# A change to a kernel

A Trainium2 kernel in raw Bass. Each change is traced through the code before it is run; then its result is given, and at the end why.

## The inputs

The reference program's inputs, by name, type and shape:

~~~text
L0_attn_x: float32 [1, 2048, 128]
L0_attn_adaptive_scale: float32 [16]
L0_attn_Wq: float32 [1024, 128]
L0_attn_bq: float32 [1024]
L0_attn_Wk: float32 [1024, 128]
L0_attn_bk: float32 [1024]
L0_attn_Wv: float32 [1024, 128]
L0_attn_bv: float32 [1024]
L0_attn_Wo: float32 [128, 1024]
L0_attn_bo: float32 [128]
L0_attn_gamma: float32 [128]
L0_attn_beta: float32 [128]
L0_ffn_in_proj_w: float32 [384, 128]
L0_ffn_in_proj_b: float32 [384]
L0_ffn_out_w: float32 [128, 128]
L0_ffn_out_b: float32 [128]
L0_ffn_gate_w: float32 [8, 128]
L0_ffn_gate_b: float32 [8]
L0_ffn_w1: float32 [8, 512, 128]
L0_ffn_b1: float32 [8, 512]
L0_ffn_w2: float32 [8, 128, 512]
L0_ffn_b2: float32 [8, 128]
L0_ffn_ln1_g: float32 [128]
L0_ffn_ln1_b: float32 [128]
L0_ffn_ln2_g: float32 [128]
L0_ffn_ln2_b: float32 [128]
L1_attn_Wq: float32 [128, 128]
L1_attn_bq: float32 [128]
L1_attn_Wk: float32 [128, 128]
L1_attn_bk: float32 [128]
L1_attn_Wv: float32 [128, 128]
L1_attn_bv: float32 [128]
L1_ffn_w_router: float32 [128, 8]
L1_ffn_w1: float32 [8, 128, 256]
L1_ffn_w3: float32 [8, 128, 256]
L1_ffn_w2: float32 [8, 256, 128]
L1_ffn_sw1: float32 [128, 256]
L1_ffn_sw3: float32 [128, 256]
L1_ffn_sw2: float32 [256, 128]
~~~

## The kernel

This version passes the check below. Parts that the changes do not touch are left out, as marked.

~~~python
from contextlib import ExitStack
import concourse.bass as bass
from concourse import mybir
F32 = mybir.dt.float32
F32R = mybir.dt.float32r
BF16 = mybir.dt.bfloat16
F16 = mybir.dt.float16
I32 = mybir.dt.int32
ALU = mybir.AluOpType
ACT = mybir.ActivationFunctionType
AX_X = mybir.AxisListType.X
P = 128
N = 2048
D = 128
NT = N // P
BLK = 512
NB = N // BLK
TPB = BLK // P
H = 16
HD = 64
VW = 2 * HD + 1
E0 = 8
# ... lines 23 to 31 left out
for _n, _w in (("ln1_g", D), ("ln1_b", D), ("ln2_g", D), ("ln2_b", D), ("gamma", D), ("beta", D),
               ("v1b", D), ("out_b", D), ("gate_b", E0)):
# ... lines 34 to 36 left out
class Count:
# ... lines 38 to 45 left out
    def value(self):
        return self.i * self.times + self.plus
BASES = {}
def base(eng, sem, value):
    key = (id(value.i), sem.name, value.times)
# ... lines 51 to 55 left out
def ge(eng, sem, value):
    if isinstance(value, Count):
# ... lines 58 to 65 stand in the diff
    def __init__(self, ctx, nc, name, space=None):
        self.step = ctx.enter_context(nc.semaphore(f"{name}_step"))
        new = lambda what, w: ctx.enter_context(nc.sbuf_tensor(f"{name}_{what}", [P, w], F32))
        sb = new if space is None else lambda what, w: space.take(w)
# ... lines 70 to 74 left out
    def stats(self, dve, src, t):
        dve.bn_stats(self.st[:, 6 * t:6 * t + 6], src[:, t * D:(t + 1) * D]).then_inc(self.step, 1)
# ... lines 77 to 79 left out
    def variance(self, dve):
# ... lines 81 to 95 left out
    def vector(self, dve, src, ready=None):
# ... lines 97 to 110 left out
class Router:
    def __init__(self, ctx, nc, name, space=None):
        self.sem = ctx.enter_context(nc.semaphore(f"{name}_route"))
        self.ex = ctx.enter_context(nc.semaphore(f"{name}_route_exp"))
        new = lambda what, w, dt=F32: ctx.enter_context(nc.sbuf_tensor(f"{name}_{what}", [P, w], dt))
        self.sb = new if space is None else lambda what, w, dt=F32: space.take(w, dt)
        self.lg, self.pr, self.eq, self.one, self.rest, self.two, self.w, self.order = (
            self.sb(x, NT * E0) for x in ("logits", "exps", "eq", "first", "rest", "second", "combine", "order"))
        self.m = self.sb("top", NT)
# ... lines 120 to 133 left out
    def choose(self, dve, logits_psum, bias):
# ... lines 135 to 150 left out
        self.step(dve, dve.tensor_tensor(self.eq[:, :], self.eq[:, :], self.order[:, :], ALU.mult))
        self.lowest(dve, self.two)
    def scalar(self, act):
        act.wait_ge(self.sem, self.LOGITS)
# ... lines 155 to 160 stand in the diff
RW = P + 2
AT_WEIGHT, AT_DEST = P, P + 1
Z_ROWS = 2 * N + TILES * P
# ... lines 164 to 169 left out
class Places:
    def __init__(self, ctx, nc, name, space=None):
        new = lambda what, w, dt=F32: ctx.enter_context(nc.sbuf_tensor(f"{name}_places_{what}", [P, w], dt))
        sb = new if space is None else lambda what, w, dt=F32: space.take(w, dt)
        self.set = ctx.enter_context(nc.semaphore(f"{name}_places_set"))
        self.ones, self.upper, self.earlier = (sb(n, P) for n in ("ones", "upper", "earlier"))
        self.same, self.steps, self.tile_no, self.before = (
            sb(n, w) for n, w in (("same", E0), ("steps", NT), ("tile_no", TILES), ("before", E0 * E0)))
# ... lines 178 to 192 left out
    def gpsimd_last(self, pool):
        by_expert = lambda t: t[:, :].rearrange("p (a b) -> p a b", b=E0)
        pool.wait_ge(self.set, self.COPIED)
        pool.affine_select(out=by_expert(self.earlier), in_=by_expert(self.earlier), compare_op=ALU.is_gt, fill=0.0, base=0,
                           pattern=[[E0, NT], [0, E0]], channel_multiplier=-1).then_inc(self.set, 1)
# ... lines 198 to 212 left out
class Sorter(Router):
    def __init__(self, ctx, nc, name, places, space=None, slots=None):
        Router.__init__(self, ctx, nc, name, space)
        sb = self.sb
        self.places = places
# ... lines 218 to 220 left out
        self.place, self.at = sb("place", NT * E0), sb("at", 2 * NT)
# ... lines 222 to 227 left out
    TOTALS = BOTH + 4
    STEPS = TOTALS + 1
    SLOTS = STEPS + 4 + 11
    ALL = SLOTS + 4
# ... lines 232 to 276 left out
def records(t):
    return t[:, :].rearrange("p (t w) -> p t w", w=RW)
SH0 = FT0 * P
CHUNKS0 = 2 * FT0
def affine_norm(dve, K, norm, src, dst, src_ready, step, done, g, b, count=0, src_from=0):
    norm.vector(dve, src, lambda t: dve.wait_ge(src_ready, src_from + t // TPB + 1))
    normalised(dve, K, norm, src, dst, step, done, g, b, count)
def normalised(dve, K, norm, src, dst, step, done, g, b, count=0):
    n = count
    for k in range(NB):
# ... lines 287 to 294 left out
        dve.tensor_tensor(tiles, tiles, spread(K.row(b), TPB), ALU.add).then_inc(done, 1)
class Kit:
    def col(self, c):
        return self.cols[:, c:c + 1]
    def row(self, name):
        at, w = ROWS[name]
        return self.rows[:, at:at + w]
STEPS = NB * NT
UNITS = H * STEPS
LAG = 4
PBUF = 7
SETS = 3
OW = HD + 1
# ... lines 308 to 316 stand in the diff
SECOND_HEAD_AT = {8: 0, 14: 1, 20: 2, 26: 3}
LATE_WEIGHTS_AT = {7: 6, 11: 7}
TAILS_AT = 4
PROJ_AT = {5 + 16 * n: n for n in range(NB)}
VALUE_UNITS = NT * 2
# ... lines 322 to 324 left out
FIRST_MAX_AT = {2 * n: EARLY + n for n in range(NT - EARLY)}
GATE_STEPS = [("sum", 0), ("add", 0), ("sum", 1), ("add", 1), ("sum", 2), ("add", 2), ("sum", 3), ("add", 3), ("start y", 0),
# ... lines 327 to 334 stand in the diff
        at.append((0, FIRST_MAX_AT[k]))
    if k + STEPS in MAX_AT and 0 < h < H:
        at.append((h, MAX_AT[k + STEPS]))
    if k in MAX_AT and h + 1 < H:
# ... lines 339 to 359 left out
    for _k, _what in jobs_of(_h).items():
# ... lines 361 to 369 left out
USE_OF = {use: n for n, use in enumerate(SHARED_USES)}
class Space:
    def __init__(self, ap):
        self.ap, self.at = ap, 0
    def take(self, w, dt=F32):
        at, self.at = self.at, self.at + 2 * w
        assert self.at <= self.ap.shape[1]
        return self.ap[:, at:self.at].bitcast(dt)
def first_block(nc, K):
    ps, ident, yT, xnT, xn_high, xn_low = K.ps, K.ident, K.yT, K.xnT, K.xn_high, K.xn_low
    bank = lambda b: ps[:, b, :]
    with ExitStack() as ctx:
        sb = lambda n, w, dt=F32, p=P: ctx.enter_context(nc.sbuf_tensor(n, [p, w], dt))
        sem = lambda n: ctx.enter_context(nc.semaphore(n))
# ... lines 384 to 393 left out
        prob_space = sb("prob_space", 3 * PBUF * BLK, F16)
        prob, prob_low = prob_space[:, 0:2 * PBUF * BLK].bitcast(F32), prob_space[:, 2 * PBUF * BLK:3 * PBUF * BLK]
        prob_high = prob.bitcast(BF16).rearrange("p (n two) -> p n two", two=2)[:, :, 1]
        w_kq, w_high, w_low = some("w_kq", P), some("w_high", P, F16), some("w_low", P, F16)
        head_cols, kq_cols = some("head_cols", 2), some("kq_cols", 2)
        wo = sb("a0_wo", D)
# ... lines 400 to 415 stand in the diff
        set_spare = Space(sets[1][:, 4 * NT * RW:5 * N])
        more_w = [[sb(f"f0_w{c}_{i}", E0 * P, F16) for i in range(2)] for c in (5, 6)]
        w_hi, w_lo = ([pair[i][:, :] for pair in in_third_set + more_w + [in_kq32]] for i in range(2))
        v_bias_low = w_lo[6][0:1, :]
        beside = q_upper[0]
        b1, owner_of_row = beside[0:64, 0:E0 * P], beside[0:64, E0 * P:E0 * P + BLK]
        b2 = beside[0:E0, E0 * P + BLK:E0 * P + BLK + 2 * D].bitcast(F32)
        row = beside[0:NT // 2, E0 * P + BLK + 2 * D:E0 * P + BLK + 2 * D + 2 * P]
# ... lines 424 to 433 stand in the diff
        h_hi, h_lo = (ctxt[:, i * N // 2:(i + 1) * N // 2].bitcast(F16) for i in range(2))
        z = lambda b, i: blk(yT, b % 2 * 2 + i)
        PAIRS, LOADS, OWNERS, RING, YS, LATE, HB = TILES // 2, (0, 8, TILES), 8, 4, 8, 2, 3
        norm_in, norm1 = Norm(ctx, nc, "n_in", set_spare), Norm(ctx, nc, "f0_n1", set_spare)
# ... lines 438 to 445 stand in the diff
        f0_w_high, f0_w_low, f0_w_late, x_split, x_second, scattered = (
            sem(f"f0_{n}") for n in ("w_high", "w_low", "w_late", "x_split", "x_second", "scattered"))
        multiplied, moved, added, x1_step, x1_ready = (
# ... lines 449 to 455 stand in the diff
            sem(f"f0_{n}") for n in ("late_step", "turned", "copied", "h_mm", "h_high", "h_low", "y_mm", "y_ready"))
# ... lines 457 to 460 left out
        summed, both_added = lambda b: TAILS + 2 * b + 1, lambda b: TAILS + 2 * b + 2
# ... lines 462 to 468 stand in the diff
        row_sent = [sem(f"row_sent{n}") for n in range(2)]
# ... lines 470 to 473 left out
        job_ready, job_done = sem("job_ready"), sem("job_done")
# ... lines 475 to 479 left out
        job_bank = lambda j: bank(S_BANKS[USE_OF["job", j] % len(S_BANKS)])
# ... lines 481 to 490 left out
        tokens = lambda t, b=None: (t[:, :] if b is None else blk(t, b)).rearrange("p (t d) -> p t d", d=D)
# ... lines 492 to 498 left out
        def value(u, first):
            t, half = divmod(u, 2)
            return values[:, t, half * 8:half * 8 + 8, first:first + HD]
        def by_head(a):
            return a.rearrange("p (h d) -> p h d", d=HD)
# ... lines 504 to 506 left out
        def _(sp):
# ... lines 508 to 531 left out
            def expert_weights(c):
                if c > 5:
                    sp.wait_ge(f0_w_late, c - 5)
                elif c > 1:
                    sp.wait_ge(f0_w_low, c - 1)
                sp.dma_start(w_raw[c % 2], K.f0_w[c]).then_inc(f0_w_loaded[c % 2], 16)
            def chosen(b):
                if b > 1:
                    sp.wait_ge(late_step, both_added(b - 2))
                for i in range(2):
                    src = K.chosen0[i * N:(i + 1) * N, :].rearrange("(p t) d -> p (t d)", p=P)
                    sp.dma_start(z(b, i), blk(src, b)).then_inc(z_loaded[b % 2], 16)
            for b in range(NB):
                sp.dma_start(tokens(yT, b), K.x[b * BLK:(b + 1) * BLK, :].rearrange("(t p) d -> p t d", p=P)).then_inc(x_loaded[b // 2], 16)
            sp.dma_start(f0_wv, K.f0_wv).then_inc(f0_loaded, 16)
            sp.dma_start(f0_wo, K.f0_wo).then_inc(f0_loaded, 16)
            sp.dma_start(K.cols[:, :], K.cols_dram).then_inc(K.consts_loaded, 16)
            sp.dma_start(K.rows[:, :], K.rows_dram.broadcast_to([P, NROW])).then_inc(K.consts_loaded, 16)
            sp.dma_start(wv, K.a0_wv).then_inc(v_loaded, 16)
            sp.dma_start(bv, K.a0_bv).then_inc(v_loaded, 16)
            sp.wait_ge(b1_step, B1_ZERO)
# ... lines 553 to 556 left out
            sp.dma_start(b2, K.f0_b2).then_inc(b1_loaded, 16)
            load(1)
            sp.wait_ge(empty_step, EMPTY_SET)
            sp.dma_start(K.sorted0.rearrange("(p j) w -> p (j w)", p=P), empty).then_inc(empty_step, 16)
            sp.wait_ge(v_part, 2)
            expert_weights(0)
            sp.wait_ge(v_bias_split, 3)
            expert_weights(1)
            move(v_bias[1:2, :], v_bias_low, v_bias_moved)
            for n in range(NB):
                moves(0, n)
            for c in range(2, 6):
                expert_weights(c)
            sp.wait_ge(x_split, 2)
            sp.dma_start(records(record[1])[:, :, 0:P], records(record[0])[:, :, 0:P]).then_inc(x_second, 16)
            expert_weights(6)
            expert_weights(7)
# ... lines 574 to 580 stand in the diff
                sp.dma_start(rows[:, a * RW:b * RW].rearrange("p (j w) -> p j w", w=RW),
# ... lines 582 to 622 left out
        def _(pe):
            def pv(u):
                h, k = divmod(u, STEPS)
                nb, mt = divmod(k, NT)
                pe.wait_ge(low_done, u + 1)
# ... lines 628 to 635 stand in the diff
                v = values[:, mt, h, :]
                for j in range(TPB):
                    o = O[:, nb % 2, j, :]
                    pe.matmul(o, buf(prob_high, j), v[:, 0:OW], start=(mt == 0 and j == 0), stop=False,
                              skip_group_check=True)
                    pe.matmul(o[:, 0:HD], buf(prob_high, j), v[:, OW:VW], start=False, stop=False, skip_group_check=True)
                    mm = pe.matmul(o, buf(prob_low, j), v[:, 0:OW], start=False, stop=(mt == NT - 1),
                                   skip_group_check=True)
                mm.then_inc(pv_done, 1)
            def job(what):
                kind, i, n = what
                j = JOB[what]
                out = job_bank(j)
                shared_bank_free(pe, ("job", j))
# ... lines 650 to 656 stand in the diff
                        mm = pe.transpose(out[:, t * P:(t + 1) * P],
                                          ctxt[:, (n * TPB + t) * P:(n * TPB + t + 1) * P], ident[:, :])
                    mm.then_inc(job_ready, 1)
                else:
                    pe.wait_ge(job_done, JOB["T", i, n] + 1)
                    pe.wait_ge(wo_loaded, i * 16 + 16)
                    pe.matmul(out, wo[:, :], ctxT[:, :], start=True, stop=True).then_inc(job_ready, 1)
            def units_of_values(a, b):
                for u in range(a, b):
                    t, half = divmod(u, 2)
                    if u == 0:
# ... lines 668 to 683 stand in the diff
                nb, mt = divmod(k, NT)
# ... lines 685 to 695 left out
                pe.matmul(unit_bank(u), k_low[s][0:HD + 1, m], blk(q_row[s], nb)[0:HD + 1, :], start=False,
                          stop=True).then_inc(scored, 1)
            def projection(f, n):
                s = f % 2
# ... lines 700 to 706 stand in the diff
                    pe.wait_ge(proj_done, f * NB + n)
# ... lines 708 to 711 left out
                pe.matmul(out, w_high[s][:, :], blk(xn_high, n), start=True, stop=False)
                pe.matmul(out, w_high[s][:, :], blk(xn_low, n), start=False, stop=False)
                pe.matmul(out, w_low[s][:, :], blk(xn_high, n), start=False, stop=True).then_inc(proj_ready, 1)
            def half_of_maximum(i):
# ... lines 716 to 721 stand in the diff
                    pe.wait_ge(max_taken, half_taken(i - 2))
                q, at = slice(nt * P, (nt + 1) * P), half_banks(i)
                pe.matmul(bank(at), q_row[0][0:HD, q], blk(k_stack[0], mb)[0:HD, :], start=True, stop=True)
                pe.matmul(bank(at + 1), q_upper[0][HD:P, q], blk(k_stack[0], mb + 1)[HD:P, :], start=True,
                          stop=True).then_inc(max_mm, 1)
            def maximum(g, nt):
# ... lines 728 to 731 left out
                pe.wait_ge(proj_done, min(H * NB, (g + 1) * NB + nt // 4 + 1))
# ... lines 733 to 739 left out
            pe.matmul(ps[:, 6, 0:D], f0_wv, f0_wo, start=True, stop=True).then_inc(multiplied, 1)
# ... lines 741 to 759 stand in the diff
                pe.wait_ge(moved, X1T_MOVED + b + 1)
                for t in range(b * TPB, (b + 1) * TPB):
                    mm = pe.matmul(ps[:, 0, t * E0:(t + 1) * E0], x1T[:, t * P:(t + 1) * P], gw, start=True, stop=True)
                return mm
            for b in range(NB):
                pe.wait_ge(x1_ready, b + 1)
                if b > 1:
                    pe.wait_ge(moved, X1T_MOVED + b - 1)
# ... lines 768 to 782 stand in the diff
                    pe.wait_ge(moved, CT_MOVED + b - 1)
# ... lines 784 to 797 stand in the diff
                pe.load(group, sorter.expert[0:1, n * OWNERS:(n + 1) * OWNERS])
                for i, register in enumerate(group):
# ... lines 800 to 808 stand in the diff
                    pe.wait_ge(job_done, JOB["N", 0, 0] + 1)
                if 2 * p in LOADS:
                    pe.wait_ge(rows_loaded[LOADS.index(2 * p)], 16)
# ... lines 812 to 818 left out
            def hidden(j):
                pe.wait_ge(copied, j // 2 + 1)
                ge(pe, h_low, j - HB + 1)
                if j == 0:
                    pe.wait_ge(f0_w_low, 4)
# ... lines 824 to 830 stand in the diff
                pe.matmul(h_bank(j), b1[0:64, w], owner_of_row[0:64, :], start=True, stop=False, skip_group_check=True)
# ... lines 832 to 876 left out
        def _(act):
            def job(what):
# ... lines 879 to 881 left out
                    return
# ... lines 883 to 889 stand in the diff
            def whole(f, n):
# ... lines 891 to 898 left out
            def expert_weights(c):
                act.wait_ge(f0_w_loaded[c % 2], c // 2 * 16 + 16)
# ... lines 901 to 925 stand in the diff
                if n == 1:
# ... lines 927 to 952 stand in the diff
                ge(act, h_mm, 2 * (p - RING) + 2)
                act.activation(xs[:, p % RING * 4 * P:(p % RING + 1) * 4 * P], x_bank(p)[:, 0:4 * P], ACT.Copy).then_inc(copied, 1)
# ... lines 955 to 983 left out
        def _(pool):
            def expert_weights(c):
                pool.wait_ge(f0_w_high, c + 1)
                pool.tensor_tensor(w_lo[c], w_raw[c % 2], w_hi[c], ALU.subtract).then_inc(f0_w_low, 1)
# ... lines 988 to 998 stand in the diff
                               base=0, pattern=[[-1, P]], channel_multiplier=1).then_inc(K.ident_ready, 1)
            pool.wait_ge(K.ident_ready, 2)
            pool.memset(b1_raw, 0.0).then_inc(b1_step, 1)
            pool.memset(empty[:, 0:EMPTY_BY_POOL], 0.0).then_inc(empty_step, 1)
            pool.wait_ge(empty_step, 2)
            pool.iota(records(empty)[:, :, AT_DEST].bitcast(I32), [[1, TILES]], base=2 * N,
# ... lines 1005 to 1011 stand in the diff
                lines = slice(32 * i, 32 * i + 32)
                pool.wait_ge(b1_step, B1_ZERO + 1 + i)
                pool.tensor_copy(owner_of_row[lines, :].rearrange("p (f w) -> p f w", w=P),
                                 ident[lines, 32 * i:32 * i + FT0].rearrange("p (f o) -> p f o", o=1).broadcast_to([32, FT0, P])
                                 ).then_inc(b1_step, 1)
# ... lines 1017 to 1047 stand in the diff
            for n in range(2 * NT):
# ... lines 1049 to 1055 stand in the diff
            for j in range(TILES):
                pool.wait_ge(y_ready, j + 1)
# ... lines 1058 to 1060 left out
            for u in range(UNITS):
                pool.wait_ge(exp_done, u + 1)
                ge(pool, pv_done, u + 1 - PBUF)
                pool.tensor_tensor(blk(prob_low, u % PBUF), blk(prob, u % PBUF), blk(prob_high, u % PBUF),
                                   ALU.subtract).then_inc(low_done, 1)
        @block.vector
        def _(dve):
            def contexts(h, nb):
                dve.wait_ge(pv_done, h * STEPS + (nb + 1) * NT)
# ... lines 1070 to 1092 left out
            def low(f, n):
                s = f % SETS
                dve.wait_ge(proj_done, f * NB + n + 1)
                dve.tensor_tensor(blk(q_stack[s], n), kq32(f, n), blk(k_stack[s], n), ALU.subtract).then_inc(split, 1)
            def maximum(g, nt):
                at = (g % 2) * NT + nt
                dve.wait_ge(max_mm, g * NT + nt + 1 + EARLY)
                dve.reduce_max(top[:, at:at + 1], ps[:, M_BANK:M_BANK + NB, :].rearrange("p b w -> p (b w)"),
                               AX_X).then_inc(max_taken, 1)
            def half_of_maximum(i):
                at = half_banks(i)
                dve.wait_ge(max_mm, i + 1)
                dve.reduce_max(halves[:, i:i + 1], ps[:, at:at + 2, :].rearrange("p b w -> p (b w)"), AX_X).then_inc(max_taken, 1)
            def whole_maxima(a, b):
# ... lines 1107 to 1117 stand in the diff
            dve.memset(empty[:, EMPTY_BY_POOL:TILES * RW], 0.0).then_inc(empty_step, 1)
            sorter.prepare(dve)
            norm_in.vector(dve, yT, lambda t: dve.wait_ge(x_loaded[t // (2 * TPB)], 32))
# ... lines 1121 to 1126 stand in the diff
            dve.wait_ge(v_part, 1)
            dve.tensor_tensor(wv_part[1], wv, wv_part[0], ALU.subtract).then_inc(v_part, 1)
            weights(0)
# ... lines 1130 to 1138 stand in the diff
            dve.wait_ge(multiplied, LOGITS_MM + 1)
            sorter.vector(dve, ps[:, 0, 0:NT * E0], K.row("gate_b"), [records(t)[:, :, AT_WEIGHT] for t in record],
# ... lines 1141 to 1155 stand in the diff
                    whole_maxima(0, NT // 2)
            whole_maxima(NT // 2, EARLY)
            weights(2)
            def tails(n):
# ... lines 1160 to 1162 left out
                dve.tensor_copy(tail_dest[:, a:b], source[:, a:b, AT_DEST].bitcast(I32)).then_inc(late_step, 1)
                dve.tensor_copy(tail_weight[:, a:b], source[:, a:b, AT_WEIGHT]).then_inc(late_step, 1)
            def low_part(j):
                dve.wait_ge(h_high, j + 1)
                dve.scalar_tensor_tensor(out=ring(h_lo, j), in0=h_bank(j), scalar=0.0, in1=ring(h_hi, j), op0=ALU.max,
                                         op1=ALU.subtract).then_inc(h_low, 1)
# ... lines 1169 to 1235 left out
def end_of_first_block(nc, K):
    ps, ident = K.ps, K.ident
    with ExitStack() as ctx:
        sb = lambda n, w: ctx.enter_context(nc.sbuf_tensor(n, [P, w], F32))
        sem = lambda n: ctx.enter_context(nc.semaphore(n))
# ... lines 1241 to 1244 left out
        x_loaded, y_turned, y_ready, s_step, s_ready, gated, x1_ready, xn_ready, xn_turned, xn1T_ready = (
            sem(f"d_{n}") for n in ("x_loaded", "y_turned", "y_ready", "s_step", "s_ready", "gated", "x1_ready",
                                    "xn_ready", "xn_turned", "xn1T_ready"))
        empty_step, w_loaded, g_ready = sem("d_empty_step"), sem("d_w_loaded"), sem("d_g_ready")
# ... lines 1249 to 1258 left out
        def _(pool):
            pool.memset(empty[:, :], 0.0).then_inc(empty_step, 1)
            pool.wait_ge(empty_step, 1)
            pool.iota(records(empty)[:, :, AT_DEST].bitcast(I32), [[1, TILES]], base=2 * N,
                      channel_multiplier=TILES).then_inc(empty_step, 1)
            K.places.gpsimd(pool)
            K.places.gpsimd_last(pool)
            for i in range(2):
                pool.iota(records(K.record[i])[:, :, AT_DEST].bitcast(I32), [[1, NT]], base=i * N,
                          channel_multiplier=NT)
# ... lines 1269 to 1324 left out
def second_block(nc, K):
    ps, ident = K.ps, K.ident
# ... lines 1327 to 1329 left out
    at = 0
# ... lines 1331 to 1337 left out
    with ExitStack() as ctx:
        sb = lambda n, w, dt=F32: ctx.enter_context(nc.sbuf_tensor(n, [P, w], dt))
        sem = lambda n: ctx.enter_context(nc.semaphore(n))
        w_hi, w_lo = ([sb(f"f1_w_{part}{c}", E1 * P, F16) for c in range(CHUNKS)] for part in ("high", "low"))
        sorter = Sorter(ctx, nc, "f1", K.places)
        scattered = sem("f1_scattered")
        with ExitStack() as inner:
# ... lines 1345 to 1354 left out
            q_mm, q_ready, v_mm, v_ready = (sem(f"a1_{n}") for n in ("q_mm", "q_ready", "v_mm", "v_ready"))
# ... lines 1356 to 1365 left out
            low = [records(t).bitcast(F16)[:, :, P:2 * P] for t in K.record]
# ... lines 1367 to 1501 left out
def shared_then_chosen_experts(nc, K, ctx, sb, sem, sorter, scattered, w_hi, w_lo):
    ps, ident, x_hi, x_lo = K.ps, K.ident, K.x_hi, K.x_lo
# ... lines 1504 to 1527 left out
    row = lambda j: rows[:, j * RW:(j + 1) * RW]
# ... lines 1529 to 1534 left out
    def _(sp):
# ... lines 1536 to 1540 left out
        for n in range(2):
            half = slice(n * N // 2, (n + 1) * N // 2)
            for dst, base in ((za, 0), (zb, N)):
                src = K.chosen1[base:base + N, :].rearrange("(p t) d -> p (t d)", p=P)
# ... lines 1545 to 1688 left out
    def _(dve):
# ... lines 1690 to 1693 left out
        def low(u):
            dve.wait_ge(h_high, u + 1)
            dve.tensor_tensor(ring(h_lo, u), ring(hu, u), ring(h_hi, u), ALU.subtract).then_inc(h_low, 1)
# ... lines 1697 to 1728 left out
def two_blocks_kernel(nc, t, out, stop_after=99):
    with ExitStack() as ctx:
        K = Kit()
        K.out = out
        (K.x, K.cols_dram, K.rows_dram, K.f0_wv, K.f0_wo, K.f0_gate_w, K.f0_b2, K.f0_w, K.f0_b1,
         K.a0_wv, K.a0_bv, K.a0_wkq, K.a0_cols, K.a0_wo, K.a1_w, K.f1_w) = (t[n] for n in NAMES)
        K.sorted0 = nc.dram_tensor("sorted0", [TILES * P, RW], F32, kind="Internal").ap()
        K.chosen0 = nc.dram_tensor("chosen0", [Z_ROWS, D], F32, kind="Internal").ap()
        K.sorted1 = nc.dram_tensor("sorted1", [TILES * P, RW], F32, kind="Internal").ap()
        K.chosen1 = nc.dram_tensor("chosen1", [Z_ROWS, D], F32, kind="Internal").ap()
        sb = lambda n, w, dt=F32: ctx.enter_context(nc.sbuf_tensor(n, [P, w], dt))
        K.ps = ctx.enter_context(nc.psum_tensor("ps", [P, 8, BLK], F32))
        K.ident, K.cols, K.rows = sb("ident", P), sb("cols", NCOL), sb("rows", NROW)
        K.g0 = sb("g0", N)
        K.ident16 = sb("ident16", P, F16)
        K.ident_ready = ctx.enter_context(nc.semaphore("ident_ready"))
        K.consts_loaded = ctx.enter_context(nc.semaphore("consts_loaded"))
        K.x2_ready = ctx.enter_context(nc.semaphore("f0_x2_ready"))
        with ExitStack() as first:
            K.yT = first.enter_context(nc.sbuf_tensor("yT", [P, N], F32))
            with ExitStack() as a:
                K.xnT = a.enter_context(nc.sbuf_tensor("xnT", [P, N], F32))
                K.xn_high, K.xn_low = (a.enter_context(nc.sbuf_tensor(n, [P, N], F16)) for n in ("xn_high", "xn_low"))
# ... lines 1752 to 1803 left out
~~~

## The check

Each version is built for the chip and then run in the instruction-level simulator with its race detector on. The run must end, and the outputs must be finite and agree with the reference within bounds. A version can fail by a data race, a semaphore race, a deadlock, NaN or inf, wrong values, a read of memory that it has not written, or a refusal by the build. The simulator fills memory that was never written with NaN and refuses most reads of bytes that still belong to an earlier tile.

## Change 1, to the kernel above

~~~diff
--- before.py
+++ after.py
@@ -58,8 +58,8 @@
         value = value.value() if isinstance(value.i, int) else base(eng, sem, value) + value.plus
     if not (isinstance(value, int) and value <= 0):
         eng.wait_ge(sem, value)
-def spread(ap, n):
-    return ap.rearrange("p (o w) -> p o w", o=1).broadcast_to([P, n, ap.shape[1]])
+def spread(ap, n, p=P):
+    return ap.rearrange("p (o w) -> p o w", o=1).broadcast_to([p, n, ap.shape[1]])
 def each(ap, w):
     return ap.rearrange("p (n o) -> p n o", o=1).broadcast_to([P, ap.shape[1], w])
 class Norm:
@@ -155,6 +155,8 @@
         act.activation(self.pr[:, :], self.lg[:, :], ACT.Exp).then_inc(self.ex, 1)
     LOGITS = E0 + 3
     CHOSEN = LOGITS + 3 + 4 + 2
+def blk2(t, i):
+    return t.bitcast(F16)[:, i * D:(i + 1) * D]
 def blk(t, b):
     return t[:, b * BLK:(b + 1) * BLK]
 TILES = 2 * N // P + E0
@@ -308,9 +310,8 @@
 S_BANKS = (0, 1)
 O_BANK = 2
 M_BANK = 4
-V_BANKS = (6, 7)
-V_RING = 3
-V_EARLY = 18
+V_BANKS = (6, 7, 0)
+V_FIRST, V_NEXT = 4, 8
 EARLY = 14
 EMPTY_BY_POOL = 2600
 EMPTY_SET = 3
@@ -327,8 +328,10 @@
               ("stats", 0), ("stats", 1), ("stats", 2), ("stats", 3), ("mean", 0), ("mean", 1), ("mean", 2), ("mean", 3),
               ("variance", 0), ("root", 0), ("apply", 0), ("apply", 1), ("apply", 2), ("apply", 3),
               ("scale", 0), ("scale", 1), ("scale", 2), ("scale", 3), ("shift", 0), ("shift", 1), ("shift", 2), ("shift", 3)]
-GATE_AT = {divmod(12 + 8 * _n, STEPS): _what for _n, _what in enumerate(GATE_STEPS)}
-ROOT_AT = divmod(12 + 8 * GATE_STEPS.index(("variance", 0)) + 2, STEPS)
+GATES_IN_Y = GATE_STEPS.index(("start y", 0)) + 1
+GATE_AT = {divmod(12 + 8 * _n, STEPS): _what for _n, _what in enumerate(GATE_STEPS[:GATES_IN_Y])}
+GATE_AT.update({divmod(12 + 32 * _n, STEPS): _what for _n, _what in enumerate(GATE_STEPS[GATES_IN_Y:], 3)})
+ROOT_AT = divmod(12 + 32 * (GATE_STEPS.index(("variance", 0)) - GATES_IN_Y + 3) + 4, STEPS)
 def maxima_at(h, k):
     at = []
     if h == 0 and k in FIRST_MAX_AT:
@@ -400,16 +403,16 @@
         with ExitStack() as before:
             in_kq32 = expert_part(7)
         kq32_both = sb("kq32", 2 * BLK)
-        top, halves = sb("top", 2 * NT), sb("top_halves", 2 * EARLY)
+        top, halves = sb("top", 2 * NT, F16), sb("top_halves", 2 * EARLY, F16)
         o_rz = some("o_rz", TPB)
         ctxt, ctxT = sb("contexts", NT * P), sb("contextsT", BLK)
-        all_ones = sb("all_ones", P, F16, 2)
+        all_ones, minus16 = sb("all_ones", P, F16, 2), sb("minus_ident", P, F16)
         kq32 = lambda f, n: ctxT[:, :] if f == 1 else blk(kq32_both, n % 2)
         O = ps[:, O_BANK:O_BANK + 2, 0:TPB * OW].rearrange("p b (j w) -> p b j w", w=OW)
-        wv, bv, v32 = ctxt[:, 0:H * HD], ctxt[0:1, H * HD:2 * H * HD], prob
+        wv, bv = ctxt[:, 0:H * HD], ctxt[0:1, H * HD:2 * H * HD]
         wv_part = [prob_low[:, i * H * HD:(i + 1) * H * HD] for i in range(2)]
         v_bias = prob_low[0:2, 2 * H * HD:3 * H * HD]
-        sorter_space = Space(prob_space[:, 2 * V_RING * BLK:2 * PBUF * BLK])
+        sorter_space = Space(prob_space[:, 2 * E0 * P:2 * PBUF * BLK])
         empty = all_values[:, 0:2 * TILES * RW].bitcast(F32)
         rows = prob_space[:, 0:2 * TILES * RW].bitcast(F32)
         record = [sets[1][:, i * 2 * NT * RW:(i + 1) * 2 * NT * RW].bitcast(F32) for i in range(2)]
@@ -424,10 +427,11 @@
         in_wo = Space(wo[:, :].bitcast(F16))
         gw, tail_weight, tail_dest = in_wo.take(E0), in_wo.take(TILES), in_wo.take(TILES, I32)
         w_raw = [ctxt[:, i * E0 * P:(i + 1) * E0 * P] for i in range(2)]
-        f0_wv, f0_wo, wvo, bias_row = (ctxT[:, i * D:(i + 1) * D] for i in range(4))
+        f0_wv, f0_wo, wvo, bias_parts = (ctxT[:, i * D:(i + 1) * D] for i in range(4))
+        bias_row, bias_high, bias_low = f0_wv, blk2(bias_parts, 0), blk2(bias_parts, 1)
         b1_raw = prob[0:64, 0:E0 * P]
         x1 = base = K.g0
-        x0 = r1 = x1T = yT
+        r1 = x1T = yT
         cT = yT[0:E0, :]
         xs = yT[:, 0:N // 2].bitcast(F16)
         ys = yT[:, N // 2:N]
@@ -438,8 +442,8 @@
         norm2 = Norm(ctx, nc, "f0_n2", Space(more_w[0][0][:, :]))
         places = Places(ctx, nc, "f0", set_spare)
         sorter = Sorter(ctx, nc, "f0", places, sorter_space, in_wo)
-        xn_ready, xn_turned, xnT_ready, x0_ready = (sem(n) for n in ("xn_ready", "xn_turned", "xnT_ready", "x0_ready"))
-        HIGH, LOW = NB, NB
+        xn_ready, xn_turned, xnT_ready, low_ready = (sem(n) for n in ("xn_ready", "xn_turned", "xnT_ready", "xn_low_ready"))
+        HIGH = NB
         x_loaded = [sem(f"x_loaded{i}") for i in range(2)]
         empty_step, b1_step, b1_loaded, f0_loaded = (sem(f"f0_{n}") for n in ("empty", "b1_step", "b1_loaded", "loaded"))
         f0_w_loaded = [sem(f"f0_w_loaded{i}") for i in range(2)]
@@ -449,7 +453,7 @@
             sem(f"f0_{n}") for n in ("multiplied", "moved", "added", "x1_step", "x1_ready"))
         WVO, A_MM, X1_TURNED, LOGITS_MM, C_TURNED, BASE_MM = 0, 2, 2 + NT, 2 + 2 * NT, 3 + 2 * NT, 3 + 3 * NT
         WVO_MOVED, X1T_MOVED, CT_MOVED = 0, 1, 1 + NB
-        BIAS_ADDED, R1_ADDED, BASE_ADDED = 0, 1, 1 + NB
+        BIAS_ADDED, BIAS_SPLIT, R1_ADDED, BASE_ADDED = 0, 2, 3, 3 + NB
         B1_ZERO, B1_SET = 1, 5
         rows_loaded = [sem(f"f0_rows_loaded{n}") for n in range(len(LOADS) - 1)]
         late_step, turned, copied, h_mm, h_high, h_low, y_mm, y_ready = (
@@ -462,7 +466,8 @@
         Y_STARTED = both_added(NB - 1) + 1
         v_loaded, v_part, v_bias_split, v_bias_moved = (
             sem(f"v_{n}") for n in ("loaded", "part", "bias_split", "bias_moved"))
-        v_mm, v_high, v_low, v_late = (sem(n) for n in ("v_mm", "v_high", "v_low", "v_late"))
+        v_mm, v_high, v_rest, v_low = (sem(n) for n in ("v_mm", "v_high", "v_rest", "v_low"))
+        minus_set = sem("minus_set")
         ones_set, ones_moved = sem("ones_set"), sem("ones_moved")
         w_loaded = [sem(f"qk_w_loaded{s}") for s in range(2)]
         wo_loaded = sem("wo_loaded")
@@ -574,7 +579,6 @@
             load(2)
             sp.wait_ge(scattered, 2 * NT * 16)
             sp.wait_ge(moved, CT_MOVED + NB)
-            sp.wait_ge(v_low, V_EARLY)
             for n, (a, b) in enumerate(zip(LOADS, LOADS[1:])):
                 if n == 1:
                     sp.wait_ge(v_mm, VALUE_UNITS)
@@ -628,8 +632,7 @@
                 if mt == 0:
                     ge(pe, ctx_ready, (h * NB + nb - 1) * 2)
                 if u == 0:
-                    pe.wait_ge(v_low, V_EARLY)
-                    pe.wait_ge(v_late, VALUE_UNITS - V_EARLY)
+                    pe.wait_ge(v_low, VALUE_UNITS)
                     pe.wait_ge(ones_set, 2)
                 at = u % PBUF * BLK
                 buf = lambda t, j: t[:, at + j * P:at + (j + 1) * P]
@@ -650,7 +653,7 @@
                 if kind == "N":
                     pe.wait_ge(max_taken, taken(i * NT + (n + 1) * NT // 2))
                     at = (i % 2) * NT + n * NT // 2
-                    pe.transpose(out[0:NT // 2, 0:P], top[:, at:at + NT // 2], ident[:, :]).then_inc(job_ready, 1)
+                    pe.transpose(out.bitcast(F16)[0:NT // 2, 0:P], top[:, at:at + NT // 2], K.ident16[:, :]).then_inc(job_ready, 1)
                 elif kind == "T":
                     pe.wait_ge(ctx_ready, ((2 * i + 1) * NB + n + 1) * 2)
                     for t in range(TPB):
@@ -668,16 +671,27 @@
                         pe.wait_ge(added, R1_ADDED + NB)
                         pe.wait_ge(v_part, 2)
                         pe.wait_ge(v_bias_moved, 16)
+                    if u == V_BANKS.index(0):
+                        pe.wait_ge(xnT_ready, HIGH + 1)
+                    if u == V_FIRST:
+                        pe.wait_ge(sorter.sem, Router.LOGITS)
                     if half == 0 and t % TPB == 0:
-                        pe.wait_ge(x0_ready, LOW + t // TPB + 1)
-                    out = bank(V_BANKS[u % 2])
-                    ge(pe, v_high, min(u - 1, V_EARLY))
-                    ge(pe, v_late, u - 1 - V_EARLY)
+                        pe.wait_ge(low_ready, t // TPB + 1)
+                    out = bank(V_BANKS[u % len(V_BANKS)])
+                    ge(pe, v_low, u - len(V_BANKS) + 1)
                     x_high, x_low = xn_high[:, t * P:(t + 1) * P], xn_low[:, t * P:(t + 1) * P]
                     pe.matmul(out, x_high, blk(wv_part[0], half), start=True, stop=False)
                     pe.matmul(out, x_high, blk(wv_part[1], half), start=False, stop=False)
                     pe.matmul(out, x_low, blk(wv_part[0], half), start=False, stop=False)
                     pe.matmul(out, all_ones[:, :], blk(v_bias, half), start=False, stop=True).then_inc(v_mm, 1)
+                    if u > 0:
+                        rest_of_values(u - 1)
+            def rest_of_values(u):
+                if u == 0:
+                    pe.wait_ge(minus_set, 1)
+                pe.wait_ge(v_high, u + 1)
+                pe.matmul(by_head(bank(V_BANKS[u % len(V_BANKS)])), minus16[:, :], value(u, 0), start=False, stop=True,
+                          skip_group_check=True).then_inc(v_rest, 1)
             def scores(u):
                 h, k = divmod(u, STEPS)
                 s = h % SETS
@@ -700,7 +714,7 @@
                 if n == 0:
                     pe.wait_ge(head_step, f * HEAD_STEPS + W_SPLIT)
                 if f == 0:
-                    pe.wait_ge(x0_ready, LOW + n + 1)
+                    pe.wait_ge(low_ready, n + 1)
                     pe.wait_ge(added, R1_ADDED + n + 1)
                     ge(pe, proj_done, n - 1)
                 if f == 1:
@@ -716,6 +730,7 @@
                 nt, mb = i // 2, i % 2 * 2
                 if i == 0:
                     pe.wait_ge(k_doubled, NB * 16)
+                    pe.wait_ge(added, BASE_ADDED + NB)
                 if i == 1:
                     pe.wait_ge(moved, CT_MOVED + NB)
                 if i > 1:
@@ -741,19 +756,25 @@
             pe.wait_ge(K.consts_loaded, 32)
             pe.matmul(ps[:, 7, 0:D], K.col(C_VB).broadcast_to([P, P]), f0_wo, start=True, stop=True).then_inc(multiplied, 1)
             pe.wait_ge(K.ident_ready, 2)
+            pe.wait_ge(added, BIAS_SPLIT + 1)
+            pe.wait_ge(moved, WVO_MOVED + 1)
+            pe.wait_ge(v_bias_split, 1)
+            for b in range(NB):
+                out = tokens(bank(4 + b))
+                pe.matmul(out, all_ones[0:1, :], spread(bias_high[0:1, :], TPB, 1), start=True, stop=False, skip_group_check=True)
+                pe.matmul(out, all_ones[0:1, :], spread(bias_low[0:1, :], TPB, 1), start=False, stop=False, skip_group_check=True)
             for t in range(NT):
                 pe.wait_ge(xn_ready, t + 1)
                 pe.transpose(ps[:, t // TPB, (t % TPB) * P:(t % TPB + 1) * P], yT[:, t * D:(t + 1) * D],
                              ident[:, :]).then_inc(xn_turned, 1)
             pe.wait_ge(moved, WVO_MOVED + 1)
-            pe.wait_ge(added, BIAS_ADDED + 1)
             for t in range(NT):
                 pe.wait_ge(xnT_ready, t // TPB + 1)
                 pe.matmul(ps[:, 4 + t // TPB, (t % TPB) * P:(t % TPB + 1) * P], xnT[:, t * P:(t + 1) * P], wvo,
-                          start=True, stop=True).then_inc(multiplied, 1)
+                          start=False, stop=True, skip_group_check=True).then_inc(multiplied, 1)
             for n in range(NB):
                 projection(0, n)
-            units_of_values(0, 4)
+            units_of_values(0, V_FIRST)
             pe.wait_ge(b1_loaded, 64)
             pe.wait_ge(xnT_ready, HIGH + NB)
             def gates(b):
@@ -768,15 +789,12 @@
                 for t in range(TPB):
                     pe.transpose(turn_bank(b)[:, t * P:(t + 1) * P], x1[:, (b * TPB + t) * P:(b * TPB + t + 1) * P],
                                  ident[:, :]).then_inc(multiplied, 1)
-                if b < NB - 1:
-                    units_of_values(4 + 2 * b, 6 + 2 * b)
                 if b > 0:
                     gates(b - 1)
             gates(NB - 1).then_inc(multiplied, 1)
-            units_of_values(10, 14)
             places.tensor_totals(pe, totals_out, sorter)
             places.tensor_ranks(pe, ranks_out, counts_out, sorter)
-            units_of_values(14, V_EARLY)
+            units_of_values(V_FIRST, V_NEXT)
             pe.wait_ge(sorter.sem, Sorter.STEPS)
             for b in range(NB):
                 if b > 1:
@@ -784,14 +802,13 @@
                 for t in range(b * TPB, (b + 1) * TPB):
                     pe.transpose(turn_bank(b)[0:E0, (t % TPB) * P:(t % TPB + 1) * P], sorter.w[:, t * E0:(t + 1) * E0],
                                  ident[:, :]).then_inc(multiplied, 1)
-            units_of_values(V_EARLY, V_EARLY + 2)
-            pe.wait_ge(sorter.sem, Sorter.ALL)
             for b in range(NB):
                 pe.wait_ge(moved, CT_MOVED + b + 1)
                 ge(pe, added, BASE_ADDED + b - 1 if b > 1 else 0)
                 for t in range(b * TPB, (b + 1) * TPB):
-                    pe.matmul(ps[:, b % 2, (t % TPB) * P:(t % TPB + 1) * P], cT[:, t * P:(t + 1) * P], b2,
+                    pe.matmul(ps[:, 4 + b % 2, (t % TPB) * P:(t % TPB + 1) * P], cT[:, t * P:(t + 1) * P], b2,
                               start=True, stop=True).then_inc(multiplied, 1)
+            pe.wait_ge(sorter.sem, Sorter.ALL)
             owner = {}
             registers = {n: [pe.alloc_register(f"owner0_{n}_{i}") for i in range(OWNERS)] for n in range(TILES // OWNERS)}
             for n, group in registers.items():
@@ -800,9 +817,11 @@
                     owner[n * OWNERS + i] = pe.snap(register, donate=True, min_val=0, max_val=(E0 - 1) * P)
             for i in range(2 * EARLY):
                 half_of_maximum(i)
-                if V_EARLY + 2 + i < VALUE_UNITS:
-                    units_of_values(V_EARLY + 2 + i, V_EARLY + 3 + i)
-            pe.wait_ge(added, BASE_ADDED + NB)
+                if V_NEXT + i < VALUE_UNITS:
+                    units_of_values(V_NEXT + i, V_NEXT + i + 1)
+                    if V_NEXT + i + 1 == VALUE_UNITS:
+                        rest_of_values(VALUE_UNITS - 1)
+            pe.wait_ge(v_low, VALUE_UNITS)
             job(("N", 0, 0))
             def turn(p):
                 if p == 0:
@@ -824,7 +843,6 @@
                     pe.wait_ge(f0_w_late, 4)
                     pe.wait_ge(b1_step, B1_SET)
                     pe.wait_ge(max_taken, taken(EARLY))
-                    pe.wait_ge(v_late, VALUE_UNITS - V_EARLY)
                 w = bass.ds(owner[j], P)
                 at = j % (2 * RING) * 2 * P
                 x_high, x_low = xs[:, at:at + P], xs[:, at + P:at + 2 * P]
@@ -883,7 +901,7 @@
                 act.wait_ge(job_ready, j + 1)
                 if kind == "N":
                     ge(act, row_sent[n], i * 16)
-                    act.activation(row[:, n * P:(n + 1) * P], job_bank(j)[0:NT // 2, 0:P], ACT.Copy,
+                    act.activation(row[:, n * P:(n + 1) * P], job_bank(j).bitcast(F16)[0:NT // 2, 0:P], ACT.Copy,
                                    scale=-1.0).then_inc(job_done, 1)
                 else:
                     act.activation(ctxT[:, :], job_bank(j), ACT.Copy).then_inc(job_done, 1)
@@ -901,25 +919,24 @@
                 act.activation(w_hi[c], w_raw[c % 2], ACT.Copy).then_inc(f0_w_high, 1)
             def units_of_values(a, b):
                 for u in range(a, b):
-                    src = bank(V_BANKS[u % 2])
                     act.wait_ge(v_mm, u + 1)
-                    if u < V_EARLY:
-                        ge(act, v_low, u - V_RING + 1)
-                        act.activation(blk(v32, u % V_RING), src, ACT.Copy)
-                    act.activation(value(u, 0), by_head(src), ACT.Copy).then_inc(v_high, 1)
+                    act.activation(value(u, 0), by_head(bank(V_BANKS[u % len(V_BANKS)])), ACT.Copy).then_inc(v_high, 1)
+                    if u > 0:
+                        rest_of_values(u - 1)
+            def rest_of_values(u):
+                act.wait_ge(v_rest, u + 1)
+                act.activation(value(u, HD + 1), by_head(bank(V_BANKS[u % len(V_BANKS)])), ACT.Copy).then_inc(v_low, 1)
             act.wait_ge(multiplied, WVO + 1)
             act.activation(wvo, ps[:, 6, 0:D], ACT.Copy).then_inc(moved, 1)
             norm_in.scalar(act)
             act.wait_ge(v_loaded, 32)
             act.activation(v_bias[0:1, :], bv, ACT.Copy).then_inc(v_bias_split, 1)
-            act.wait_ge(empty_step, EMPTY_SET + 16)
             act.activation(wv_part[0], wv, ACT.Copy).then_inc(v_part, 1)
             for b in range(NB):
                 act.wait_ge(xn_turned, TPB * (b + 1))
                 act.activation(blk(xnT, b), bank(b), ACT.Copy).then_inc(xnT_ready, 1)
             for b in range(NB):
                 act.activation(blk(xn_high, b), bank(b), ACT.Copy).then_inc(xnT_ready, 1)
-            act.wait_ge(b1_step, B1_SET)
             for n in range(NB):
                 whole(0, n)
                 high(0, n)
@@ -927,26 +944,27 @@
                     expert_weights(0)
             norm1.scalar(act)
             expert_weights(1)
-            units_of_values(0, 4)
+            act.wait_ge(empty_step, EMPTY_SET + 16)
+            units_of_values(0, V_FIRST)
             expert_weights(2)
             for b in range(NB):
                 act.wait_ge(multiplied, X1_TURNED + TPB * (b + 1))
                 act.activation(blk(x1T, b), turn_bank(b), ACT.Copy).then_inc(moved, 1)
-                if b < NB - 1:
-                    units_of_values(4 + 2 * b, 6 + 2 * b)
             act.activation(record_high[0], tokens(x1), ACT.Copy).then_inc(x_split, 1)
             expert_weights(3)
             sorter.scalar(act)
-            units_of_values(10, V_EARLY)
             expert_weights(4)
             expert_weights(5)
+            units_of_values(V_FIRST, V_NEXT)
             for b in range(NB):
                 act.wait_ge(multiplied, C_TURNED + TPB * (b + 1))
                 act.activation(blk(cT, b), turn_bank(b)[0:E0, :], ACT.Copy).then_inc(moved, 1)
-            units_of_values(V_EARLY, V_EARLY + 4)
+            units_of_values(V_NEXT, V_NEXT + 6)
             expert_weights(6)
+            units_of_values(V_NEXT + 6, V_NEXT + 10)
             expert_weights(7)
-            units_of_values(V_EARLY + 4, VALUE_UNITS)
+            units_of_values(V_NEXT + 10, VALUE_UNITS)
+            rest_of_values(VALUE_UNITS - 1)
             job(("N", 0, 0))
             def sorted_x(p):
                 act.wait_ge(turned, p + 1)
@@ -988,11 +1006,6 @@
             def low(n):
                 pool.wait_ge(proj_done, n + 1)
                 pool.tensor_tensor(blk(q_stack[0], n), kq32(0, n), blk(k_stack[0], n), ALU.subtract).then_inc(split, 1)
-            def units_of_values(a, b):
-                for u in range(a, b):
-                    pool.wait_ge(v_high, u + 1)
-                    pool.tensor_tensor(value(u, HD + 1), by_head(blk(v32, u % V_RING)), value(u, 0),
-                                       ALU.subtract).then_inc(v_low, 1)
             pool.memset(ident[:, :], 0.0).then_inc(K.ident_ready, 1)
             pool.wait_ge(K.ident_ready, 1)
             pool.affine_select(out=ident[:, :], in_=ident[:, :], compare_op=ALU.not_equal, fill=1.0,
@@ -1005,7 +1018,25 @@
                       channel_multiplier=TILES).then_inc(empty_step, 1)
             pool.tensor_copy(K.ident16[:, :], ident[:, :])
             pool.memset(all_ones[:, :], 1.0).then_inc(v_bias_split, 1)
+            pool.wait_ge(v_bias_split, 1)
+            pool.tensor_scalar(minus16[:, :], ident[:, :], -1.0, None, ALU.mult).then_inc(minus_set, 1)
             places.gpsimd(pool)
+            for b in range(NB):
+                pool.wait_ge(xnT_ready, HIGH + b + 1)
+                pool.tensor_tensor(blk(xn_low, b), blk(xnT, b), blk(xn_high, b), ALU.subtract).then_inc(low_ready, 1)
+            pool.wait_ge(v_bias_split, 2)
+            pool.tensor_tensor(v_bias_low, bv, v_bias[0:1, :], ALU.subtract).then_inc(v_bias_split, 1)
+            pool.wait_ge(v_bias_split, 3)
+            low(0)
+            low(1)
+            expert_weights(0)
+            low(2)
+            low(3)
+            expert_weights(1)
+            places.gpsimd_last(pool)
+            for i in range(2):
+                pool.iota(records(record[i])[:, :, AT_DEST].bitcast(I32), [[1, NT]], base=i * N, channel_multiplier=NT)
+            expert_weights(2)
             pool.wait_ge(b1_loaded, 64)
             pool.tensor_copy(b1, b1_raw).then_inc(b1_step, 1)
             for i in range(2):
@@ -1017,31 +1048,9 @@
             pool.wait_ge(b1_step, B1_SET - 1)
             pool.tensor_tensor(b1[32:64, :], b1_raw[32:64, :], b1[32:64, :], ALU.subtract).then_inc(b1_step, 1)
             pool.wait_ge(b1_step, B1_SET)
-            pool.wait_ge(added, BIAS_ADDED + 1)
-            for b in range(NB):
-                pool.wait_ge(xn_turned, TPB * (b + 1))
-                pool.tensor_tensor(tokens(x0, b), tokens(yT, b), spread(bias_row, TPB), ALU.add).then_inc(x0_ready, 1)
-            pool.wait_ge(v_bias_split, 2)
-            pool.tensor_tensor(v_bias_low, bv, v_bias[0:1, :], ALU.subtract).then_inc(v_bias_split, 1)
-            for b in range(NB):
-                pool.wait_ge(xnT_ready, HIGH + b + 1)
-                pool.tensor_tensor(blk(xn_low, b), blk(xnT, b), blk(xn_high, b), ALU.subtract).then_inc(x0_ready, 1)
-            low(0)
-            low(1)
-            expert_weights(0)
-            low(2)
-            low(3)
-            expert_weights(1)
-            places.gpsimd_last(pool)
-            for i in range(2):
-                pool.iota(records(record[i])[:, :, AT_DEST].bitcast(I32), [[1, NT]], base=i * N, channel_multiplier=NT)
-            units_of_values(0, 4)
-            expert_weights(2)
-            units_of_values(4, 10)
             pool.wait_ge(x_split, 1)
             pool.tensor_tensor(record_low[0], tokens(x1), record_high[0], ALU.subtract).then_inc(x_split, 1)
             expert_weights(3)
-            units_of_values(10, V_EARLY)
             pool.wait_ge(empty_step, EMPTY_SET + 16)
             pool.wait_ge(x_second, 16)
             pool.wait_ge(sorter.sem, Sorter.SLOTS)
@@ -1049,7 +1058,6 @@
                 i, t = divmod(n, NT)
                 pool.indirect_dma_start(K.sorted0, bass.IndirectOffsetOnAxis(sorter.slot[:, n:n + 1], 0),
                                         records(record[i])[:, t, :], None).then_inc(scattered, 16)
-            pool.wait_ge(v_low, V_EARLY)
             pool.memset(k_low[0][HD:HD + 1, :], 1.0).then_inc(ones_set, 1)
             pool.wait_ge(ones_set, 1)
             pool.memset(values[:, :, :, HD], 1.0).then_inc(ones_set, 1)
@@ -1107,11 +1115,6 @@
                 dve.wait_ge(max_taken, half_taken(2 * b - 1))
                 dve.tensor_reduce(top[:, a:b], halves[:, 2 * a:2 * b].rearrange("p (q two) -> p q two", two=2), AX_X,
                                   ALU.max).then_inc(max_taken, 1)
-            def units_of_values(a, b):
-                for u in range(a, b):
-                    dve.wait_ge(v_high, u + 1)
-                    dve.tensor_tensor(value(u, HD + 1), by_head(bank(V_BANKS[u % 2])), value(u, 0),
-                                      ALU.subtract).then_inc(v_late, 1)
             def expert_weights(c):
                 dve.wait_ge(f0_w_high, c + 1)
                 dve.tensor_tensor(w_lo[c], w_raw[c % 2], w_hi[c], ALU.subtract).then_inc(f0_w_late, 1)
@@ -1121,6 +1124,10 @@
             dve.wait_ge(K.consts_loaded, 32)
             dve.wait_ge(multiplied, WVO + 2)
             dve.tensor_tensor(bias_row, ps[:, 7, 0:D], K.row("out_b"), ALU.add).then_inc(added, 1)
+            dve.wait_ge(added, BIAS_ADDED + 1)
+            dve.tensor_copy(bias_high, bias_row).then_inc(added, 1)
+            dve.wait_ge(added, BIAS_ADDED + 2)
+            dve.tensor_tensor(bias_low, bias_row, bias_high, ALU.subtract).then_inc(added, 1)
             for t in range(NT):
                 norm_in.apply(dve, yT, yT, t, xn_ready)
             places.vector(dve, ident)
@@ -1130,9 +1137,8 @@
             def residual(t):
                 if t % TPB == 0:
                     b = t // TPB
-                    dve.wait_ge(x0_ready, b + 1)
                     dve.wait_ge(multiplied, A_MM + TPB * (b + 1))
-                    dve.tensor_tensor(blk(r1, b), bank(4 + b), blk(x0, b), ALU.add).then_inc(added, 1)
+                    dve.tensor_tensor(blk(r1, b), bank(4 + b), blk(yT, b), ALU.add).then_inc(added, 1)
                     dve.wait_ge(added, R1_ADDED + b + 1)
             norm1.vector(dve, r1, residual)
             normalised(dve, K, norm1, r1, x1, x1_step, x1_ready, "ln1_g", "ln1_b")
@@ -1141,15 +1147,12 @@
                           totals_out, ranks_out, counts_out)
             expert_weights(4)
             expert_weights(5)
-            units_of_values(V_EARLY, V_EARLY + 2)
             for b in range(NB):
                 dve.wait_ge(multiplied, BASE_MM + TPB * (b + 1))
-                dve.tensor_tensor(blk(base, b), bank(b % 2), blk(x1, b), ALU.add).then_inc(added, 1)
+                dve.tensor_tensor(blk(base, b), bank(4 + b % 2), blk(x1, b), ALU.add).then_inc(added, 1)
             weights(1)
             for i in range(2 * EARLY):
                 half_of_maximum(i)
-                if V_EARLY + 2 + i < VALUE_UNITS:
-                    units_of_values(V_EARLY + 2 + i, V_EARLY + 3 + i)
                 if i in LATE_WEIGHTS_AT:
                     expert_weights(LATE_WEIGHTS_AT[i])
                 if i == NT - 1:
~~~

### Trace

1. Hunks in order.
- `spread` gains `p`; `blk2` gives F16 views of an F32 slice.
- `V_BANKS` becomes (6, 7, 0); `V_FIRST, V_NEXT = 4, 8`; the gate schedule moves.
- `top`, `halves` become F16; `minus16` is new; `v32` goes; `sorter_space` starts at `2 * E0 * P`.
- `bias_row` moves onto `f0_wv`; `bias_high`, `bias_low` lie in the fourth slice of `ctxT`; `x0` goes.
- Semaphores: `low_ready`, `v_rest`, `minus_set` arrive; `x0_ready`, `v_late` go; `added` gains two counts.
- SP drops a wait on `v_low`.
- PE: bias matmuls into banks 4 to 7, a matmul by `minus16` per value unit, base matmuls in banks 4 and 5, an F16 transpose.
- ACT: `rest_of_values`, waits on `b1_step` and `empty_step` dropped or moved.
- Pool: `minus16`, reordered splits, no value work.
- DVE: bias split, residual from `yT`, base from banks 4 and 5, no value work.

2. `sorter_space`: `b1_raw = prob[0:64, 0:E0 * P]` is 1024 F32 columns, which is 2048 F16 columns of `prob_space`. The new start is 2·8·128 = 2048, so they touch but do not overlap. The end, 2·7·512 = 7168, is unchanged.

3. Bias parts. DVE waits `multiplied >= WVO + 2` = 2 and writes `bias_row` over `f0_wv`. Does PE still read `f0_wv`? The only printed reader is the first product, which is count 1, so no. Counts on `added`: sum gives 1, high gives 2, low gives 3, and PE waits `BIAS_SPLIT + 1` = 3. `R1_ADDED = 3` follows and `BASE_ADDED = 3 + NB` = 7. All increments of `added` printed are DVE's. The counts agree.

4. Bias banks. For b = 0 the output is bank 4, for b = 3 bank 7. Bank 6 held `wvo`, read by ACT before `moved` 1; bank 7 was read by DVE before `added` 1; both are awaited. The first bias matmul has `start=True` over all 512 columns and 128 partitions, so every bit is cleared and then set. The low part and the 16 later products with `start=False` accumulate, as the Trainium skill's PSUM page describes for a matmul without `first_mm`. The right side is [1, 4, 128] through `spread(..., TPB, 1)`; the left is `all_ones[0:1, :]`, one partition by 128. Shapes agree.

5. Who has written `all_ones` when these matmuls read it? Pool writes it: `pool.memset(all_ones[:, :], 1.0).then_inc(v_bias_split, 1)`. PE guards the read with `pe.wait_ge(v_bias_split, 1)`. ACT also increments that semaphore: `act.activation(v_bias[0:1, :], bv, ACT.Copy).then_inc(v_bias_split, 1)`. The two engines do not wait for each other on it: ACT waits `v_loaded` 32, and the next wait on the semaphore by Pool before the third increment asks for 2, the sum of both.

6. Could something else place Pool's memset before ACT's copy? ACT's printed predecessors are `multiplied >= WVO + 1` (PE), `norm_in.scalar` (fed by DVE's `norm_in.vector`, which follows `dve.memset(empty...)` and `sorter.prepare(dve)`), and `v_loaded`. The load of `wv` and `bv` on SP stands before `sp.wait_ge(b1_step, B1_ZERO)`, so no printed wait there hangs on Pool. The bodies of `sorter.prepare` and `norm_in.scalar` are left out; the printed lines show no Pool dependence.

7. Could another PE wait cover the memset? `K.ident_ready >= 2` is signalled by the `affine_select`, several Pool instructions earlier than the memset. `added >= 3` comes from DVE and `moved >= 1` from ACT. `consts_loaded` comes from DMA. None carries Pool's memset. So value 1 may mean that ACT has copied the bias while `all_ones` is still unwritten. The wait of 1 can be met by either of two unordered increments, and the other increment is unordered with the wait.

8. The same holds for Pool's own new line, `pool.wait_ge(v_bias_split, 1)` before the `minus16` write. There the data does not depend on it, since `minus16` reads `ident`, awaited by `K.ident_ready` 2. The wait is still one that ACT or Pool can satisfy. Does the older use differ? `pool.wait_ge(v_bias_split, 2)` needs both counts and the third count follows that wait on Pool, so `sp.wait_ge(v_bias_split, 3)` is exact. `empty_step` likewise is awaited at 2 after one Pool and one DVE count. Of the waits on these two semaphores, only the two new ones ask for part of the sum of two unordered increments.

9. Value units. u = 0, 1, 2 use banks 6, 7, 0; u = 3 waits `v_low >= 1`. PE issues the rest of unit u-1 after unit u, and ACT copies high of u, then low of u-1. Unit 3 needs low of 0, which follows high of 1 on ACT: no cycle. At u = 31 both sides end with `rest_of_values(VALUE_UNITS - 1)`. PE adds units 8 to 31 at i = 0 to 23; ACT's ranges 8–14, 14–18, 18–32 match.

10. Does the late weight order deadlock? ACT splits chunk 6 after unit 13, available at PE's i = 5; DVE wants it at i = 7. ACT splits chunk 7 after unit 17, at i = 9; DVE wants it at i = 11. `half_of_maximum(9)` needs maxima through 7, which DVE takes before its chunk 6 work. This closes.

11. The matmul by `minus16` has an F16 identity and an F16 moving operand from `value(u, 0)`, after `v_high >= u + 1`; the bits are set, so it subtracts. The transpose of `top` writes F16 to an F16 view of PSUM with `K.ident16`, matching the input dtype. Count per row is 128, even and contiguous, so the paired 2-byte writes land in place.

12. Base matmuls use banks 4 and 5, and `half_of_maximum(0)` waits `BASE_ADDED + NB`. Residual adds bank 4 + b to `yT`; the Pool addition that read `yT` is gone. `turn_bank` and `ranks_out` are left out, so bank 0 against them is not judged.

13. Ranking. The arithmetic, counts and value pipeline hold. The fault is `v_bias_split >= 1`, on Pool before `minus16` and on PE before the bias matmuls: two engines' unordered increments can meet it. It exists on every schedule, since the unordered second increment does not depend on which lands first. The unordered read of `all_ones` is its consequence and possible only when ACT is first. The forecast is a semaphore race.

Verdict before the run: it fails with a semaphore race (chance of passing: 12 in 100).

### Result

The version failed with a semaphore race.

~~~text
SemaphoreRace: Activation (I-23045) increments semaphore 152:v_bias_split from 1 to 2 and is not ordered after Pool (I-26955)'s wait for it >= 1, which can be met by Pool (I-26953) (incremented it to 1) and also by this update: on hardware the wait may pass after either.
~~~

## Trying a fix

Steps 7 and 8 found it. Pool's I-26953 is the memset of `all_ones`, the wait of I-26955 is the one placed before the `minus16` write, and Activation's I-23045 copies the bias. The same slip stands on PE. Both waits of 1 go; PE takes a count from Pool alone, which `minus_set` gives.

~~~diff
--- before.py
+++ after.py
@@ -759,5 +759,5 @@
             pe.wait_ge(added, BIAS_SPLIT + 1)
             pe.wait_ge(moved, WVO_MOVED + 1)
-            pe.wait_ge(v_bias_split, 1)
+            pe.wait_ge(minus_set, 1)
             for b in range(NB):
                 out = tokens(bank(4 + b))
@@ -1019,5 +1019,4 @@
             pool.tensor_copy(K.ident16[:, :], ident[:, :])
             pool.memset(all_ones[:, :], 1.0).then_inc(v_bias_split, 1)
-            pool.wait_ge(v_bias_split, 1)
             pool.tensor_scalar(minus16[:, :], ident[:, :], -1.0, None, ALU.mult).then_inc(minus_set, 1)
             places.gpsimd(pool)
~~~

`minus_set` has one increment, on Pool behind the memset, so PE's wait covers `all_ones`. `minus16` reads only `ident`, already awaited. The sums of 2 and 3 on `v_bias_split` stay whole, and no count or space moves. The risk is that the check does not take the later Pool completion as covering the memset, although the uncounted copy into `K.ident16` relies on the same order. Left-out bank assignments may also hide a second fault. A pass is likelier than not. Chance of passing: 68 in 100.

The patched version passed the check.

The run confirms that both unsafe waits are gone and that the check takes the completion of the `minus16` write as covering the earlier memset of `all_ones`; the patched version was not run on a chip. The patch cures the fault and keeps the whole change. The bias matmuls on PE now also wait for `minus16`, which they do not read. Neither hunk was tested alone.

## Why change 1 failed

The deciding rule is the check's, for a wait for at least a count: an increment that the wait did not count, and that could meet it in place of one counted, is safe only when it is ordered after the wait or after the increments counted. Before the change, the printed waits on `v_bias_split` asked for 2 or 3, the full sum at that point.

PE's wait had the same ambiguity as Pool's and, by the code, a chip could pass it on ACT's count and read `all_ones` unwritten, spoiling the bias (not run).

The trace in hindsight. Steps 5, 7 and 8 decided it: two engines feed `v_bias_split`, no other PE wait carries the memset, and Pool's new wait is the one the message names. One remark in step 5 is false: Pool's next wait on `v_bias_split` after the memset asks for 1, not 2, as step 8 then shows. Step 6 rested on the left-out `sorter.prepare` and `norm_in.scalar`; the message settles that ACT's update is not ordered after the wait. Step 10 rested on the left-out `half_taken`, and step 12 left `turn_bank` and `ranks_out` open; the patched version, which keeps those lines, shows no fault there.

To carry over. When a change adds a wait for a smaller count on a semaphore that several engines already increment, list every increment that could reach that count; unless the others are ordered after the wait, or after the increments it counts, wait for the full sum, if that closes no cycle, or on a semaphore that only the needed event increments or, for a compute event, only compute instructions of its engine.
